# A change to a kernel

A Trainium2 kernel in Tile. Each change is traced through the code before it is run; then its result is given, and at the end why.

## The inputs

From the reference program:

~~~python
kernel_name = 'mk_macaron_d1_jaxref_r4_37a46c'
_drawn_inputs = setup_inputs
def setup_inputs(seed: int=0):
    np.random.seed(seed)
    _w = jnp.asarray
    def _L0_attn_setup():
        import jax, jax.numpy as jnp
        import numpy as np
        H = 16
        def _split_heads(t):
            B, N, D = t.shape
            return t.reshape(B, N, H, D // H).transpose(0, 2, 1, 3)
        key = jax.random.key(seed)
        ks = jax.random.split(key, 9)
        B, N, D = (4, 1024, 256)
        mk = lambda k, shape: jax.random.normal(k, shape, dtype=jnp.float32) * 0.02
        return {'x': jax.random.normal(ks[0], (B, N, D), dtype=jnp.float32), 'Wq': mk(ks[1], (D, D)), 'bq': mk(ks[2], (D,)), 'Wk': mk(ks[3], (D, D)), 'bk': mk(ks[4], (D,)), 'Wv': mk(ks[5], (D, D)), 'bv': mk(ks[6], (D,)), 'Wo': mk(ks[7], (D, D)), 'bo': mk(ks[8], (D,))}
    _L0_attn_in = _L0_attn_setup()
    def _L0_ffn_setup():
        import jax, jax.numpy as jnp
        import numpy as np
        E = 8
        K = 2
        CF = 1.25
        key = jax.random.key(seed)
        kx, kr, kg, ku, kd = jax.random.split(key, 5)
        D, F = (256, 1024)
        x = jax.random.normal(kx, (4, 512, D), dtype=jnp.float32)
        router_w = 0.02 * jax.random.normal(kr, (E, D), dtype=jnp.float32)
        wg = jax.random.normal(kg, (E, D, F), dtype=jnp.float32) / np.sqrt(D)
        wu = jax.random.normal(ku, (E, D, F), dtype=jnp.float32) / np.sqrt(D)
        wd = jax.random.normal(kd, (E, F, D), dtype=jnp.float32) / np.sqrt(F)
        return {'x': x, 'router_w': router_w, 'wg': wg, 'wu': wu, 'wd': wd}
    _L0_ffn_in = _L0_ffn_setup()
    _d = {'L0_attn_x': _L0_attn_in['x'], 'L0_attn_Wq': _L0_attn_in['Wq'], 'L0_attn_bq': _L0_attn_in['bq'], 'L0_attn_Wk': _L0_attn_in['Wk'], 'L0_attn_bk': _L0_attn_in['bk'], 'L0_attn_Wv': _L0_attn_in['Wv'], 'L0_attn_bv': _L0_attn_in['bv'], 'L0_attn_Wo': _L0_attn_in['Wo'], 'L0_attn_bo': _L0_attn_in['bo'], 'L0_ffn_router_w': _L0_ffn_in['router_w'], 'L0_ffn_wg': _L0_ffn_in['wg'], 'L0_ffn_wu': _L0_ffn_in['wu'], 'L0_ffn_wd': _L0_ffn_in['wd']}
    _x0 = _d['L0_attn_x']
    _d['L0_attn_x'] = jax.random.normal(jax.random.fold_in(jax.random.key(seed), 1), (4, 2048, 256), dtype=_x0.dtype)
    del _x0
    return _d
def setup_inputs(seed=0):
    import zlib
    import numpy as np
    out = dict(_drawn_inputs(seed))
    spreads = {}
    factors = {'L0_attn_Wq': 26.057,
     'L0_attn_bq': 200.0,
     'L0_attn_Wv': 8.0,
     'L0_attn_bv': 5.917,
     'L0_attn_Wo': 6.276}
    for name, (base, spread) in spreads.items():
        noise = np.random.default_rng([zlib.crc32(name.encode()), seed]).standard_normal(out[name].shape)
        drawn = base * np.exp(spread * noise) if base else spread * noise
        out[name] = jnp.asarray(drawn.astype(out[name].dtype))
    for name, factor in factors.items():
        out[name] = (out[name] * factor).astype(out[name].dtype)
    return out
~~~

## The kernel

This version passes the check below. Parts that the changes do not touch are left out, as marked.

~~~python
from contextlib import ExitStack
import concourse.bass as bass
import concourse.tile as tile
from concourse import mybir
from concourse.masks import make_identity
# ... lines 6 to 11 stand in the diff
AX = mybir.AxisListType
PSUM = bass.MemoryType.PSUM
DRAM = bass.MemoryType.DRAM
P = 128
H = 16
EPS = 1e-5
QSCALE = (16**0.5) ** (-0.25)
NOWHERE = 8191
# ... lines 20 to 35 left out
):
    nc = tc.nc
    B, N, D = x_in.shape
    E, _, F = wg.shape
    NJ = N // P
    T = B * NJ
    DC = D // P
    FC = F // P
    CAP = max(1, int(1.25 * B * N / E))
    ST = CAP // P
    CH = 4
    W = D + 2 * E
    const = ctx.enter_context(tc.tile_pool(name="const", bufs=1))
# ... lines 49 to 64 stand in the diff
    )
    heads = const.tile([P, P], F32, name="heads")
    nc.gpsimd.affine_select(
        out=heads, in_=ones, compare_op=ALU.is_ge, fill=0.0, base=0,
        pattern=[[-16, P // 16], [0, 16]], channel_multiplier=1,
    )
    nc.gpsimd.affine_select(
        out=heads, in_=heads, compare_op=ALU.is_ge, fill=0.0, base=15,
        pattern=[[16, P // 16], [0, 16]], channel_multiplier=-1,
# ... lines 74 to 103 stand in the diff
                ins.ins,
                other.ins.name,
                mybir.DependencyInfo(mybir.DependencyClass.Sync, mybir.DependencyReason.DATA),
                reason=why,
# ... lines 108 to 243 stand in the diff
    class RowList:
        def __init__(self, e, pool, ppool):
            self.e, self.pool, self.ppool = e, pool, ppool
            self.lo = {}
        def high(self):
            hi = self.pool.tile([P, T, HI], F16, tag="hi", name="hi", bufs=2)
            self.hv = self.pool.tile([P, T, 2, HI], F16, tag="hv", name="hv", bufs=2)
            shape = [P, T, HI]
            nc.vector.tensor_tensor(
# ... lines 253 to 262 stand in the diff
            shape = [P, TG, P]
            nc.vector.tensor_tensor(
                lo, spread(count.unsqueeze(1), shape),
                spread(slot_lo[:, self.e, g * TG : (g + 1) * TG].unsqueeze(2), shape), ALU.is_equal,
            )
            self.lo[g] = lo
        def products(self, g):
            lo = self.lo.pop(g)
            for t in range(g * TG, (g + 1) * TG):
                q = slice(t % Q * 32, t % Q * 32 + 32)
                nc.tensor.matmul(
                    self.ps[q, :], self.hv[:, t, :, :].rearrange("p k i -> p (k i)"), lo[:, t % TG, :],
                    start=(t < Q), stop=(t >= T - Q),
                )
        def end(self):
            sums = self.pool.tile([P, P], F32, tag="sums", name="sums", bufs=2)
            nc.scalar.copy(sums, self.ps)
            self.ps = self.ppool.tile([P, P], F32, tag="ix", name="ixT", bufs=1)
            nc.tensor.transpose(self.ps, sums, ident)
            ixf = self.pool.tile([P, HI], F32, tag="ixf", name="ixf", bufs=2)
            nc.vector.tensor_reduce(ixf, self.ps.rearrange("p (g i) -> p i g", i=HI), AX.X, ALU.add)
# ... lines 284 to 303 stand in the diff
            e, i0, n = chunks[k]
            got[k] = []
            for i in range(i0, i0 + n):
                r = pool.tile([P, W], F32, tag="r", name="r", bufs=14)
                nc.gpsimd.indirect_dma_start(
                    out=r, out_offset=None, in_=src[:, :],
                    in_offset=bass.IndirectOffsetOnAxis(ap=lists[e][:, i : i + 1], axis=0),
                )
                got[k].append(r)
# ... lines 313 to 316 left out
        def turn(k, c):
            if k >= len(chunks):
                return
            n = chunks[k][2]
            if c == 0:
                xTs[k] = pool.tile([P, DC, CH * P], F32, tag="xsT", name="xsT", bufs=2)
            ps = ppool.tile([P, CH * P], F32, tag="tr", name="tr", bufs=1)
# ... lines 324 to 331 stand in the diff
            first.low(g)
            first.products(g)
        lists[0] = first.end()
# ... lines 335 to 348 stand in the diff
                for f in range(FC):
                    fs = slice(f * P, (f + 1) * P)
                    pg = ppool.tile([P, CH * P], F32, tag="pg", name="pg", bufs=2)
# ... lines 352 to 365 left out
                    if f < CH:
                        blank(k + 1, f)
                    if f in (4, 6):
                        turn(k + 1, (f - 4) // 2)
                    if e + 1 < E:
# ... lines 371 to 389 stand in the diff
                    for f in range(FC):
                        nc.tensor.matmul(
                            po, hs[f][:, i * P : (i + 1) * P], wdt[:, f, :], start=(f == 0), stop=(f == FC - 1)
# ... lines 393 to 395 left out
                    ins = nc.gpsimd.indirect_dma_start(
                        out=dst[:, :],
                        out_offset=bass.IndirectOffsetOnAxis(ap=lists[e][:, i0 + i : i0 + i + 1], axis=0),
                        in_=eo, in_offset=None, compute_op=ALU.add,
                    )
                    tc.declare_no_dep(ins.ins, group=f"{name}{e}", reason="an expert's rows are distinct")
                    tc.add_to_no_dep_group(f"{name}{e}", ins.ins)
                    after(ins, sent[e - 1], "the rows' earlier sums")
# ... lines 404 to 410 stand in the diff
        wvx = const.tile([P, DC, D], F32, name="wvx")
        wox = const.tile([P, DC, W1], F32, name="wox")
        bqs = const.tile([P, D], F32, name="bqs")
        bvT = const.tile([P, DC], F32, name="bvT")
        boT = const.tile([P, DC], F32, name="boT")
        box = const.tile([P, W1], F32, name="box")
        mask = const.tile([P, P], F32, name="mask")
        nc.sync.dma_start(out=wqx[:, :, 0:D], in_=wq.rearrange("(c p) e -> p c e", p=P))
        nc.sync.dma_start(out=wvx, in_=wv.rearrange("(c p) e -> p c e", p=P))
        nc.sync.dma_start(out=wox[:, :, 0:D], in_=wo.rearrange("(c p) e -> p c e", p=P))
        nc.sync.dma_start(out=bqs, in_=bq.partition_broadcast(P))
# ... lines 422 to 436 stand in the diff
                    ps[:, c * D + k * P : c * D + (k + 1) * P], wox[:, k, c * P : (c + 1) * P], ident
# ... lines 438 to 444 stand in the diff
                    ps[:, k * E : (k + 1) * E], woT[:, c, k * P : (k + 1) * P], wqx[:, c, D:],
# ... lines 446 to 452 stand in the diff
            nc.tensor.matmul(ps[:, :E], bob, wqx[:, c, D:], start=(c == 0), stop=(c == DC - 1))
        nc.scalar.mul(box[:, D:], ps[:, :E], 1.0 / H)
# ... lines 455 to 467 stand in the diff
            nc.gpsimd.memset(r[:, :, D:], 1.0)
            ring.append(r)
        def stats(t, n):
            for i in range(t, t + n):
# ... lines 472 to 480 stand in the diff
                for c in range(DC):
                    nc.tensor.transpose(ps[:, k, c, :], xw[:, 2 * i + k, c * P : (c + 1) * P], ident)
            xT[i] = pool.tile([P, 2, DC, P], F32, tag="xT", name="xT", bufs=3)
            nc.scalar.copy(xT[i], ps)
        def project(i):
            qp[i] = ppool.tile([P, 2, 2 * D], F32, tag="qp", name="qp", bufs=1)
# ... lines 487 to 521 left out
            ps = ppool.tile([P, DC, 2, P], F32, tag="tr", name="trq", bufs=2)
# ... lines 523 to 529 left out
        def sums(i):
            b, first, last = i // PB, i % PB == 0, i % PB == PB - 1
# ... lines 532 to 540 left out
        parts = {}
# ... lines 542 to 550 left out
            ps = ppool.tile([P, DC, D], F32, tag="tr", name="trg", bufs=2)
# ... lines 552 to 557 left out
        def context_3(b):
            gT = parts[b]
            ps = ppool.tile([P, DC, D], F32, tag="tr", name="ctx", bufs=2)
# ... lines 561 to 567 left out
            for k in range(DC):
                nc.vector.scalar_tensor_tensor(
                    cxT[:, k, :], ps[:, k, 0:P], bvT[:, k : k + 1], mask, ALU.add, ALU.mult
                )
# ... lines 572 to 584 stand in the diff
                        ps[:, k, 0:W1], qT[i][:, c, k, :], mo[i // PB][:, c, :], start=(c == 0), stop=(c == DC - 1)
# ... lines 586 to 613 stand in the diff
                b3 = (i - 3) // PB - 1 if (i - 3) % PB == 0 else -1
# ... lines 615 to 621 stand in the diff
                if has(i):
                    turn_x(i)
                if has(i - 2):
                    share(i - 2)
                if has(i + 1):
# ... lines 627 to 632 left out
                if has(b3, B):
                    context_2(b3)
                if has(i - 1):
                    largest(i - 1)
                if has(i - 3):
                    turn_q(i - 3)
# ... lines 639 to 691 stand in the diff
]
_OUTS = [((4, 2048, 256), "float32")]
def kernel(**inputs):
# ... lines 695 to 701 left out
    for name in _INS:
        a = _np.ascontiguousarray(inputs[name])
        arrays[f"in_{name}_dram"] = a
        args.append(nc.dram_tensor(f"in_{name}_dram", a.shape, _mybir.dt.from_np(a.dtype), kind="ExternalInput").ap())
    for i, (shape, dtype) in enumerate(_OUTS):
        dt = _mybir.dt.from_np(_np.dtype(dtype))
        args.append(nc.dram_tensor(f"out_{i}_dram", shape, dt, kind="ExternalOutput").ap())
# ... lines 709 to 711 left out
    got = tuple(r.results[0][f"out_{i}_dram"] for i in range(len(_OUTS)))
    return got[0]
~~~

## The check

Each version is built for the chip and then run in the instruction-level simulator with its race detector on. The run must end, and the outputs must be finite and agree with the reference within bounds. A version can fail by a data race, a semaphore race, a deadlock, NaN or inf, wrong values, a read of memory that it has not written, or a refusal by the build. The simulator fills memory that was never written with NaN and refuses most reads of bytes that still belong to an earlier tile. Tile gives a tile its slot at its first write; tiles of one tag take their slots in the order in which the code first writes them, while other ready work may be reordered; a deadlock over slots is found when the kernel is built.

## Change 1, to the kernel above

~~~diff
--- before.py
+++ after.py
@@ -6,6 +6,7 @@
 from concourse._compat import with_exitstack
 F32 = mybir.dt.float32
 F16 = mybir.dt.float16
+I16 = mybir.dt.int16
 I32 = mybir.dt.int32
 AF = mybir.ActivationFunctionType
 ALU = mybir.AluOpType
@@ -49,16 +50,18 @@
     dram = ctx.enter_context(tc.tile_pool(name="dram", bufs=1, space=DRAM))
     rows = [dram.tile([B * N, W], F32, name=f"rows{k}") for k in range(2)]
     acc = dram.tile([B * N, D], F32, name="acc")
-    def of_batch(ap, b):
-        return ap[b * N : (b + 1) * N, :].rearrange("(p j) d -> p j d", p=P)
-    x_dram = [x_in[b].rearrange("(p j) d -> p j d", p=P) for b in range(B)]
-    out_dram = [out[b].rearrange("(p j) d -> p j d", p=P) for b in range(B)]
-    out_rows = out.rearrange("b n d -> (b n) d")
+    def tiles_of(ap):
+        return ap.rearrange("(t p) d -> p t d", p=P)
+    x_rows, out_rows = x_in.rearrange("b n d -> (b n) d"), out.rearrange("b n d -> (b n) d")
+    x_tiles, out_tiles, acc_tiles = tiles_of(x_rows), tiles_of(out_rows), tiles_of(acc)
     JL = NJ // 4
+    GT = T // (P // E)
     ident = const.tile([P, P], F32, name="ident")
     make_identity(nc, ident)
     ones = const.tile([P, P], F32, name="ones")
     nc.gpsimd.memset(ones, 1.0)
+    row_of_ones = const.tile([P, GT * P], F32, name="row_of_ones")
+    nc.gpsimd.memset(row_of_ones, 1.0)
     before = const.tile([P, P], F32, name="before")
     nc.gpsimd.affine_select(
         out=before, in_=ones, compare_op=ALU.is_gt, fill=0.0, base=0, pattern=[[1, P]], channel_multiplier=-1
@@ -74,30 +77,26 @@
     )
     rev = const.tile([P, E], F32, name="rev")
     nc.gpsimd.iota(rev, pattern=[[-1, E]], base=E, channel_multiplier=0, allow_small_or_imprecise_dtypes=True)
-    count = const.tile([P, P], F16, name="count")
-    nc.gpsimd.iota(count, pattern=[[1, P]], base=0, channel_multiplier=0, allow_small_or_imprecise_dtypes=True)
-    row_in = const.tile([P, B, NJ], F16, name="row_in")
-    nc.gpsimd.iota(
-        row_in, pattern=[[0, B], [1, NJ]], base=0, channel_multiplier=NJ, allow_small_or_imprecise_dtypes=True
-    )
-    row_of = const.tile([P, B, NJ], F16, name="row_of")
-    nc.gpsimd.iota(
-        row_of, pattern=[[N, B], [0, NJ]], base=0, channel_multiplier=0, allow_small_or_imprecise_dtypes=True
-    )
-    cont = const.tile([P, 2 * E * B, NJ], F32, name="cont")
-    nc.gpsimd.memset(cont, 1.0)
-    nc.gpsimd.memset(cont[:, :, 0:1], 0.0)
-    eps = const.tile([P, 1], F32, name="eps")
-    nc.gpsimd.memset(eps, EPS)
+    count = const.tile([P, P], I16, name="count")
+    nc.gpsimd.iota(count, pattern=[[1, P]], base=0, channel_multiplier=0)
+    row_in = const.tile([P, 1], F32, name="row_in")
+    nc.gpsimd.iota(row_in, pattern=[[0, 1]], base=0, channel_multiplier=1, allow_small_or_imprecise_dtypes=True)
+    row_of = const.tile([P, T], F16, name="row_of")
+    nc.gpsimd.iota(row_of, pattern=[[P, T]], base=0, channel_multiplier=0, allow_small_or_imprecise_dtypes=True)
+    group = const.tile([P, P], F16, name="group")
+    nc.gpsimd.tensor_copy(group, heads)
+    ahead = const.tile([P, P], F16, name="ahead")
+    nc.gpsimd.tensor_tensor(ahead, heads, before, ALU.mult)
+    minus_half = const.tile([P, 1], F32, name="minus_half")
+    nc.gpsimd.memset(minus_half, -0.5)
     wr = const.tile([E, D], F32, name="wr")
     nc.scalar.dma_start(out=wr, in_=router_w)
-    wrT = const.tile([P, DC, E], F32, name="wrT")
+    wrx = const.tile([P, DC, 32], F32, name="wrx")
     mv = const.tile([P, T, 2], F32, name="mv")
     rstd = const.tile([P, T], F32, name="rstd")
     shift = const.tile([P, T], F32, name="shift")
-    logits = const.tile([P, T, E], F32, name="logits")
-    slot_lo = const.tile([P, E, T], F16, name="slot_lo")
-    slot_hi = const.tile([P, E, T], F16, name="slot_hi")
+    slot_lo = const.tile([P, E, T], I16, name="slot_lo")
+    slot_hi = const.tile([P, E, T], I16, name="slot_hi")
     def after(ins, others, why):
         for other in others:
             tc.add_manual_dep(
@@ -108,136 +107,145 @@
             )
     def spread(ap, shape):
         return ap.to_broadcast(shape)
-    def norm_stats(x, b, pool):
-        for j in range(NJ):
-            st = pool.tile([P, 6], F32, tag="st", name="st", bufs=4)
-            nc.vector.bn_stats(st, x[:, j, :])
-            nc.vector.bn_aggr(mv[:, b * NJ + j, :], st)
+    def deviation(var, n, pool, dst):
+        ve = pool.tile([P, NJ], F32, tag="ve", name="ve", bufs=4)
+        nc.gpsimd.tensor_scalar(ve[:, :n], var, EPS, None, ALU.add)
+        nc.gpsimd.tensor_tensor(dst, ve[:, :n], spread(minus_half, [P, n]), ALU.pow)
+    def norm_of_batch(st, b, pool):
         ts = slice(b * NJ, (b + 1) * NJ)
-        sd = pool.tile([P, NJ], F32, tag="sd", name="sd", bufs=2)
-        nc.scalar.activation(sd, mv[:, ts, 1], AF.Sqrt, bias=eps)
-        nc.vector.reciprocal(rstd[:, ts], sd)
-    def normed(x, t, dst):
-        nc.vector.tensor_scalar(
-            dst, x[:, t % NJ, :], mv[:, t, 0:1], rstd[:, t : t + 1], ALU.subtract, ALU.mult
-        )
-    def transposed(src, pool, ppool, bufs=4):
-        ps = ppool.tile([P, DC, P], F32, tag="tr", name="tr")
-        for c in range(DC):
-            nc.tensor.transpose(ps[:, c, :], src[:, c * P : (c + 1) * P], ident)
-        dst = pool.tile([P, DC, P], F32, tag="xT", name="xT", bufs=bufs)
-        nc.scalar.copy(dst, ps)
-        return dst
-    def router_logits(x, xnw, b, pool, ppool):
-        norm_stats(x, b, pool)
-        for t in range(b * NJ, (b + 1) * NJ):
-            normed(x, t, xnw[:, t, 0:D])
-            xT = transposed(xnw[:, t, :], pool, ppool)
-            lg = ppool.tile([P, D], F32, tag="py", name="lg", bufs=2)
-            for c in range(DC):
-                nc.tensor.matmul(lg[:, :E], xT[:, c, :], wrT[:, c, :], start=(c == 0), stop=(c == DC - 1))
-            nc.vector.tensor_copy(logits[:, t, :], lg[:, :E])
-    def route(xnw, to, pool, ppool):
-        full = [P, T, E]
+        me, mo, ve, vo = (st[:, ts, k] for k in (1, 4, 2, 5))
         def new(name):
-            return pool.tile(full, F32, name=name)
-        def per_token(name):
-            return pool.tile([P, T], F32, name=name)
-        def per_expert(name, dtype=F32):
-            return pool.tile([P, E], dtype, name=name)
+            return pool.tile([P, NJ], F32, tag=name, name=name, bufs=2)
+        s, d, v = new("nsum"), new("ndif"), new("nvar")
+        nc.vector.tensor_tensor(d, me, mo, ALU.subtract)
+        nc.vector.tensor_tensor(v, ve, vo, ALU.add)
+        nc.vector.tensor_tensor(d, d, d, ALU.mult)
+        nc.vector.tensor_tensor(s, me, mo, ALU.add)
+        nc.vector.tensor_scalar(v, v, 1.0 / D, None, ALU.mult)
+        nc.vector.scalar_tensor_tensor(v, d, 0.25, v, ALU.mult, ALU.add)
+        deviation(v, NJ, pool, rstd[:, ts])
+        nc.vector.scalar_tensor_tensor(shift[:, ts], s, -0.5, rstd[:, ts], ALU.mult, ALU.mult)
+    def norm_row(xw, t, engine):
+        row, sc, sh = xw[:, t, 0:D], rstd[:, t : t + 1], shift[:, t : t + 1]
+        if engine is nc.scalar:
+            nc.scalar.activation(row, row, AF.Identity, bias=sh, scale=sc)
+        else:
+            engine.tensor_scalar(row, row, sc, sh, ALU.mult, ALU.add)
+    def choose(xw, w, b, pool):
+        ts = slice(b * NJ, (b + 1) * NJ)
+        full = [P, NJ, E]
+        def new(name):
+            return pool.tile(full, F32, tag=name, name=name, bufs=1)
+        def small(name):
+            return pool.tile([P, NJ], F32, tag=name, name=name, bufs=1)
         def tt(o, a, b, op):
             nc.vector.tensor_tensor(o, a, b, op)
         def tok(a):
             return spread(a.unsqueeze(2), full)
-        mx, sm, rs = per_token("mx"), per_token("sm"), per_token("rs")
-        prob, tmp = new("prob"), new("tmp")
-        nc.vector.tensor_reduce(mx, logits, AX.X, ALU.max)
-        tt(prob, logits, tok(mx), ALU.subtract)
-        nc.scalar.activation(prob, prob, AF.Exp)
-        nc.vector.tensor_reduce(sm, prob, AX.X, ALU.add)
+        revs = spread(rev.unsqueeze(1), full)
+        ex, tmp, p0, p1 = new("ex"), new("tmp"), new("p0"), new("p1")
+        mx, rs, b1, sm = small("mx"), small("rs"), small("b1"), small("sm")
+        tt(ex, xw[:, ts, D : D + E], tok(rstd[:, ts]), ALU.mult)
+        yield
+        nc.vector.tensor_reduce(mx, ex, AX.X, ALU.max)
+        tt(ex, ex, tok(mx), ALU.subtract)
+        nc.scalar.activation(ex, ex, AF.Exp)
+        yield
+        nc.vector.scalar_tensor_tensor(tmp, ex, 1.0, revs, ALU.is_equal, ALU.mult)
+        nc.vector.tensor_reduce(mx, tmp, AX.X, ALU.max)
+        yield
+        tt(p0, tmp, tok(mx), ALU.is_equal)
+        nc.vector.tensor_reduce(sm, ex, AX.X, ALU.add)
+        yield
         nc.vector.reciprocal(rs, sm)
-        tt(prob, prob, tok(rs), ALU.mult)
-        revs = spread(rev.unsqueeze(1), full)
-        pick, best = [new(f"pick{k}") for k in range(2)], [per_token(f"best{k}") for k in range(2)]
-        for k in range(2):
-            nc.vector.tensor_reduce(best[k], prob, AX.X, ALU.max)
-            tt(tmp, prob, tok(best[k]), ALU.is_equal)
-            tt(tmp, tmp, revs, ALU.mult)
-            nc.vector.tensor_reduce(mx, tmp, AX.X, ALU.max)
-            tt(pick[k], tmp, tok(mx), ALU.is_equal)
-            if k == 0:
-                nc.vector.scalar_tensor_tensor(prob, pick[0], -2.0, prob, ALU.mult, ALU.add)
-        tt(sm, best[0], best[1], ALU.add)
-        nc.vector.tensor_scalar(sm, sm, 1e-6, None, ALU.add)
-        nc.vector.reciprocal(rs, sm)
-        for k in range(2):
-            tt(best[k], best[k], rs, ALU.mult)
-        efull = [P, E, T]
-        def ex(a):
-            return spread(a.unsqueeze(2), efull)
-        w, etmp = pool.tile(efull, F32, name="w"), pool.tile(efull, F32, name="etmp")
-        tt(pick[0], pick[0], tok(best[0]), ALU.mult)
-        tt(pick[1], pick[1], tok(best[1]), ALU.mult)
-        tt(w, pick[0].rearrange("p t e -> p e t"), pick[1].rearrange("p t e -> p e t"), ALU.add)
-        by_token = w.rearrange("p e t -> p t e")
-        nc.vector.tensor_scalar(xnw[:, :, D : D + E], by_token, 0.5, None, ALU.mult)
-        nc.vector.tensor_scalar(xnw[:, :, D + E :], by_token, 0.0, None, ALU.is_gt)
-        for b in range(B):
-            nc.sync.dma_start(out=of_batch(to, b), in_=xnw[:, b * NJ : (b + 1) * NJ, :])
-        thr, cand, take = per_expert("thr", I32), per_expert("cand", I32), per_expert("take", I32)
-        part = per_expert("part")
+        nc.vector.scalar_tensor_tensor(ex, p0, -2.0, ex, ALU.mult, ALU.add)
+        yield
+        nc.vector.tensor_reduce(b1, ex, AX.X, ALU.max)
+        tt(tmp, ex, tok(b1), ALU.is_equal)
+        yield
+        tt(tmp, tmp, revs, ALU.mult)
+        nc.vector.tensor_reduce(mx, tmp, AX.X, ALU.max)
+        yield
+        tt(p1, tmp, tok(mx), ALU.is_equal)
+        tt(b1, b1, rs, ALU.mult)
+        yield
+        nc.vector.scalar_tensor_tensor(sm, rs, 1e-6, b1, ALU.add, ALU.add)
+        nc.vector.reciprocal(sm, sm)
+        tt(rs, rs, sm, ALU.mult)
+        tt(b1, b1, sm, ALU.mult)
+        yield
+        tt(p0, p0, tok(rs), ALU.mult)
+        tt(p1, p1, tok(b1), ALU.mult)
+        yield
+        tt(p0, p0, p1, ALU.add)
+        nc.vector.tensor_copy(w[:, :, ts].rearrange("p e t -> p t e"), p0)
+        yield
+        nc.vector.tensor_scalar(xw[:, ts, D : D + E], p0, 0.5, None, ALU.mult)
+        nc.vector.tensor_scalar(xw[:, ts, D + E :], p0, 0.0, None, ALU.is_gt)
+    def write_rows(xw, to, b):
+        ts = slice(b * NJ, (b + 1) * NJ)
+        nc.sync.dma_start(out=tiles_of(to)[:, ts, :], in_=xw[:, ts, :])
+    def route(w, pool, ppool):
+        FULL = [P, GT * P]
+        def new(name):
+            return pool.tile(FULL, F32, name=name)
+        def one(name, dtype=F32, n=1):
+            return pool.tile([P, n], dtype, name=name)
+        ps = ppool.tile([P, GT, P], F32, tag="turn", name="turn", bufs=1)
+        by_group = w.rearrange("p e (g r) -> p r (e g)", r=GT)
+        for r in range(GT):
+            nc.tensor.transpose(ps[:, r, :], by_group[:, r, :], ident)
+        wt = new("wt")
+        nc.vector.tensor_copy(wt, ps.rearrange("p r q -> p (r q)"))
+        thr, cand, take = one("thr", I32), one("cand", I32), one("take", I32)
+        part = one("part", F16)
+        above, tie = new("above"), new("tie")
         nc.vector.memset(thr, 0)
         nc.vector.memset(cand, 1 << 29)
         for bit in range(29, -1, -1):
-            tt(etmp, w, ex(cand.bitcast(F32)), ALU.is_ge)
-            nc.vector.tensor_reduce(part, etmp, AX.X, ALU.add)
-            ps = ppool.tile([P, 2 * E * B], F32, tag="cnt", name="reach", bufs=2)
-            nc.tensor.matmul(ps[:, :E], ones, part, start=True, stop=True)
-            nc.vector.tensor_scalar(take, ps[:, :E], float(CAP), float(1 << bit), ALU.is_ge, ALU.mult)
+            nc.vector.tensor_scalar(
+                above, wt, cand.bitcast(F32), 0.0, ALU.is_ge, ALU.add, accum_out=part
+            )
+            cnt = ppool.tile([P, 4], F32, tag="cnt", name="reach", bufs=1)
+            nc.tensor.matmul(cnt[:, :1], group, part, start=True, stop=True)
+            nc.vector.tensor_scalar(take, cnt[:, :1], float(CAP), float(1 << bit), ALU.is_ge, ALU.mult)
             if bit:
                 nc.vector.scalar_tensor_tensor(
                     cand, thr, 1 << (bit - 1), take, ALU.bitwise_or, ALU.bitwise_or
                 )
-            tt(thr, thr, take, ALU.bitwise_or)
-        thr_f = ex(thr.bitcast(F32))
-        masks = pool.tile([P, 2, E, T], F32, name="masks")
-        above, tie = masks[:, 0], masks[:, 1]
-        S = pool.tile([P, 2, E, T], F32, name="S")
-        tot = pool.tile([P, 2 * E, B], F32, name="tot")
-        cross = pool.tile([P, 2 * E, B], F32, name="cross")
-        need = per_expert("need")
-        tt(above, w, thr_f, ALU.is_gt)
-        tt(tie, w, thr_f, ALU.is_equal)
-        nc.vector.tensor_tensor_scan(
-            S.rearrange("p m e t -> p (m e t)"), cont.rearrange("p g j -> p (g j)"),
-            masks.rearrange("p m e t -> p (m e t)"), 0.0, ALU.mult, ALU.add,
+            nc.vector.tensor_tensor(thr, thr, take, ALU.bitwise_or)
+        thr_f = thr.bitcast(F32)
+        parts = one("parts", F16, 2)
+        nc.vector.tensor_scalar(above, wt, thr_f, 0.0, ALU.is_gt, ALU.add, accum_out=parts[:, 0:1])
+        nc.vector.tensor_scalar(tie, wt, thr_f, 0.0, ALU.is_equal, ALU.add, accum_out=parts[:, 1:2])
+        cnt = ppool.tile([P, 4], F32, tag="cnt", name="all", bufs=1)
+        nc.tensor.matmul(cnt[:, 0:1], group, parts[:, 0:1], start=True, stop=True)
+        nc.tensor.matmul(cnt[:, 1:3], ahead, parts, start=True, stop=True)
+        Sa, St = new("Sa"), new("St")
+        nc.vector.tensor_tensor_scan(St, row_of_ones, tie, 0.0, ALU.mult, ALU.add)
+        nums = one("nums", n=4)
+        need, off_a, off_t, need_t = (nums[:, k : k + 1] for k in range(4))
+        nc.vector.tensor_scalar(need, cnt[:, 0:1], -1.0, float(CAP), ALU.mult, ALU.add)
+        nc.vector.tensor_copy(nums[:, 1:3], cnt[:, 1:3])
+        nc.vector.tensor_tensor(need_t, need, off_t, ALU.subtract)
+        nc.vector.tensor_tensor_scan(Sa, row_of_ones, above, 0.0, ALU.mult, ALU.add)
+        nc.vector.scalar_tensor_tensor(tie, St, need_t, tie, ALU.is_le, ALU.mult)
+        nc.gpsimd.tensor_tensor(above, above, tie, ALU.add)
+        nc.vector.tensor_scalar(St, St, off_t, need, ALU.add, ALU.min)
+        nc.vector.scalar_tensor_tensor(Sa, Sa, off_a, St, ALU.add, ALU.add)
+        nc.vector.scalar_tensor_tensor(Sa, Sa, float(-1 - NOWHERE), above, ALU.add, ALU.mult)
+        ps = ppool.tile([P, GT, P], F32, tag="turn", name="back", bufs=1)
+        for r in range(GT):
+            nc.tensor.transpose(ps[:, r, :], Sa[:, r * P : (r + 1) * P], ident)
+        slot = pool.tile([P, E * T], I16, name="slot")
+        nc.vector.tensor_scalar(
+            slot.rearrange("p (q r) -> p q r", r=GT), ps.rearrange("p r q -> p q r"),
+            float(NOWHERE), None, ALU.add,
         )
-        by_run = S.rearrange("p m e (b j) -> p (m e b) j", b=B)
-        nc.vector.tensor_copy(tot, by_run[:, :, NJ - 1].rearrange("p (g b) -> p g b", b=B))
-        nc.vector.memset(cross, 0.0)
-        for b in range(1, B):
-            tt(cross[:, :, b], cross[:, :, b - 1], tot[:, :, b - 1], ALU.add)
-        nc.vector.tensor_reduce(part, tot[:, 0:E, :], AX.X, ALU.add)
-        ps = ppool.tile([P, 2 * E * B], F32, tag="cnt", name="all", bufs=2)
-        nc.tensor.matmul(ps[:, :E], ones, part, start=True, stop=True)
-        nc.vector.tensor_scalar(need, ps[:, :E], -1.0, float(CAP), ALU.mult, ALU.add)
-        ps = ppool.tile([P, 2 * E * B], F32, tag="cnt", name="ahead", bufs=2)
-        nc.tensor.matmul(ps, before, tot.rearrange("p g b -> p (g b)"), start=True, stop=False)
-        nc.tensor.matmul(ps, ones, cross.rearrange("p g b -> p (g b)"), start=False, stop=True)
-        tt(by_run, by_run, spread(ps.unsqueeze(2), [P, 2 * E * B, NJ]), ALU.add)
-        tt(etmp, S[:, 1], ex(need), ALU.is_le)
-        tt(tie, tie, etmp, ALU.mult)
-        tt(above, above, tie, ALU.add)
-        tt(S[:, 1], S[:, 1], ex(need), ALU.min)
-        tt(S[:, 0], S[:, 0], S[:, 1], ALU.add)
-        slot = pool.tile(efull, I32, name="slot")
-        half = pool.tile(efull, I32, name="half")
-        nc.vector.scalar_tensor_tensor(etmp, S[:, 0], float(-1 - NOWHERE), above, ALU.add, ALU.mult)
-        nc.vector.tensor_scalar(slot, etmp, float(NOWHERE), None, ALU.add)
-        nc.vector.tensor_scalar(half, slot, 7, None, ALU.logical_shift_right)
-        nc.vector.tensor_copy(slot_hi, half)
-        nc.vector.tensor_scalar(half, slot, P - 1, None, ALU.bitwise_and)
-        nc.vector.tensor_copy(slot_lo, half)
+        nc.vector.tensor_scalar(
+            slot_hi.rearrange("p e t -> p (e t)"), slot, 7, None, ALU.logical_shift_right
+        )
+        nc.vector.tensor_scalar(slot_lo.rearrange("p e t -> p (e t)"), slot, P - 1, None, ALU.bitwise_and)
     TG = 8
     Q = P // 32
     HI = 32 // 2
@@ -253,10 +261,8 @@
                 hi, spread(count[:, :HI].unsqueeze(1), shape),
                 spread(slot_hi[:, self.e, :].unsqueeze(2), shape), ALU.is_equal,
             )
-            for k, val in enumerate((row_in, row_of)):
-                nc.vector.tensor_tensor(
-                    self.hv[:, :, k, :], hi, spread(val.rearrange("p b j -> p (b j)").unsqueeze(2), shape), ALU.mult
-                )
+            nc.vector.tensor_scalar(self.hv[:, :, 0, :], hi, row_in, None, ALU.mult)
+            nc.vector.tensor_tensor(self.hv[:, :, 1, :], hi, spread(row_of.unsqueeze(2), shape), ALU.mult)
             self.ps = self.ppool.tile([P, P], F32, tag="ix", name="ix", bufs=1)
         def low(self, g):
             lo = self.pool.tile([P, TG, P], F16, tag="lo", name="lo", bufs=4)
@@ -284,20 +290,21 @@
             ix = self.pool.tile([P, HI], I32, tag="ixs", name="ixs", bufs=3)
             nc.vector.tensor_copy(ix, ixf)
             return ix
-    def experts(name, src, dst, wait_for, wpool, pool, ppool):
-        chunks = [(e, i0, min(CH, ST - i0)) for e in range(E) for i0 in range(0, ST, CH)]
-        weights, lists, got, xTs = {}, {}, {}, {}
+    def load_expert(e, wpool, weights):
+        if e >= E:
+            return
+        wgt = wpool.tile([P, DC, F], F32, tag="wgt", name="wgt")
+        wut = wpool.tile([P, DC, F], F32, tag="wut", name="wut")
+        wdt = wpool.tile([P, FC, D], F32, tag="wdt", name="wdt")
+        nc.sync.dma_start(out=wgt, in_=wg[e].rearrange("(c p) f -> p c f", p=P))
+        nc.sync.dma_start(out=wut, in_=wu[e].rearrange("(c p) f -> p c f", p=P))
+        nc.sync.dma_start(out=wdt, in_=wd[e].rearrange("(f p) d -> p f d", p=P))
+        weights[e] = wgt, wut, wdt
+    def experts(name, src, dst, wait_for, weights, wpool, pool, ppool):
+        SIZES = [ST % CH] * (ST % CH > 0) + [CH] * (ST // CH)
+        chunks = [(e, sum(SIZES[:k]), n) for e in range(E) for k, n in enumerate(SIZES)]
+        lists, got, xTs = {}, {}, {}
         sent = {-1: list(wait_for)}
-        def load(e):
-            if e >= E:
-                return
-            wgt = wpool.tile([P, DC, F], F32, tag="wgt", name="wgt")
-            wut = wpool.tile([P, DC, F], F32, tag="wut", name="wut")
-            wdt = wpool.tile([P, FC, D], F32, tag="wdt", name="wdt")
-            nc.sync.dma_start(out=wgt, in_=wg[e].rearrange("(c p) f -> p c f", p=P))
-            nc.sync.dma_start(out=wut, in_=wu[e].rearrange("(c p) f -> p c f", p=P))
-            nc.sync.dma_start(out=wdt, in_=wd[e].rearrange("(f p) d -> p f d", p=P))
-            weights[e] = wgt, wut, wdt
         def gather(k):
             if k >= len(chunks):
                 return
@@ -324,8 +331,6 @@
             for i in range(n):
                 nc.tensor.transpose(ps[:, i * P : (i + 1) * P], got[k][i][:, c * P : (c + 1) * P], ident)
             nc.vector.tensor_copy(xTs[k][:, c, : n * P], ps[:, : n * P])
-        load(0)
-        load(1)
         first = RowList(0, pool, ppool)
         first.high()
         for g in range(T // TG):
@@ -335,14 +340,14 @@
         gather(0)
         gather(1)
         with tc.manual_schedule(engines={mybir.EngineType.PE, mybir.EngineType.DVE, mybir.EngineType.Activation}):
-            for i in range(CH):
+            for i in range(chunks[0][2]):
                 blank(0, i)
             for c in range(DC):
                 turn(0, c)
             for k, (e, i0, n) in enumerate(chunks):
                 wgt, wut, wdt = weights[e]
                 xT = xTs.pop(k)
-                step = i0 // CH
+                step = k % len(SIZES)
                 if step == 0 and e + 1 < E:
                     following = RowList(e + 1, pool, ppool)
                 hs = []
@@ -371,19 +376,18 @@
                         if step == 0:
                             if f == 0:
                                 following.high()
+                            elif f % 2 == 0:
+                                following.low(f // 2 - 1)
+                            if f == FC - 1:
+                                following.products(0)
+                        elif step == 1:
+                            if f < 5:
+                                following.low(f + 3)
+                            if f + 1 < FC:
+                                following.products(f + 1)
                             else:
-                                following.low(f - 1)
-                            if f >= 3:
-                                following.products(f - 3)
-                        elif step == 1:
-                            if f == 0:
-                                following.low(FC - 1)
-                            if f in (1, 2, 3):
-                                following.products(f + FC - 4)
-                            if f == 5:
                                 lists[e + 1] = following.end()
-                    if f == 6:
-                        gather(k + 2)
+                gather(k + 2)
                 for i in range(n):
                     bank = ppool.tile([P, 2, D], F32, tag="po", name="po", bufs=2)
                     po = bank[:, 0, :]
@@ -404,7 +408,7 @@
                     sent.setdefault(e, []).append(ins)
                 del got[k]
                 if i0 + n == ST:
-                    load(e + 2)
+                    load_expert(e + 2, wpool, weights)
     W1 = D + E
     def attention_weights(pool, ppool):
         wqx = const.tile([P, DC, W1], F32, name="wqx")
@@ -422,15 +426,15 @@
         nc.sync.dma_start(out=bvT, in_=bv.rearrange("(c p) -> p c", p=P))
         nc.sync.dma_start(out=boT, in_=bo.rearrange("(c p) -> p c", p=P))
         nc.sync.dma_start(out=box[:, 0:D], in_=bo.partition_broadcast(P))
-        nc.gpsimd.tensor_copy(wqx[:, :, D:], wrT)
-        for w, n in ((wqx, W1), (wvx, D)):
-            ps = ppool.tile([P, 2 * D], F32, tag="prep", name="means", bufs=1)
+        nc.gpsimd.tensor_copy(wqx[:, :, D:], wrx[:, :, :E])
+        for w in (wqx[:, :, 0:D], wvx):
+            ps = ppool.tile([P, 2 * D], F32, tag="turn", name="means", bufs=1)
             for c in range(DC):
-                nc.tensor.matmul(ps[:, :n], ones, w[:, c, :], start=(c == 0), stop=(c == DC - 1))
-            mean = pool.tile([P, W1], F32, tag="mean", name="mean", bufs=2)
-            nc.scalar.mul(mean[:, :n], ps[:, :n], 1.0 / D)
-            nc.gpsimd.tensor_tensor(w, w, spread(mean[:, :n].unsqueeze(1), [P, DC, n]), ALU.subtract)
-        ps = ppool.tile([P, 2 * D], F32, tag="prep", name="woT", bufs=1)
+                nc.tensor.matmul(ps[:, :D], ones, w[:, c, :], start=(c == 0), stop=(c == DC - 1))
+            mean = pool.tile([P, D], F32, tag="mean", name="mean", bufs=2)
+            nc.scalar.mul(mean, ps[:, :D], 1.0 / D)
+            nc.gpsimd.tensor_tensor(w, w, spread(mean.unsqueeze(1), [P, DC, D]), ALU.subtract)
+        ps = ppool.tile([P, 2 * D], F32, tag="turn", name="woT", bufs=1)
         for c in range(DC):
             for k in range(DC):
                 nc.tensor.transpose(
@@ -438,7 +442,7 @@
                 )
         woT = pool.tile([P, DC, D], F32, name="woT")
         nc.scalar.copy(woT, ps.rearrange("p (c e) -> p c e", c=DC))
-        ps = ppool.tile([P, 2 * D], F32, tag="prep", name="wor", bufs=1)
+        ps = ppool.tile([P, 2 * D], F32, tag="turn", name="wor", bufs=1)
         for k in range(DC):
             for c in range(DC):
                 nc.tensor.matmul(
@@ -446,7 +450,7 @@
                     start=(c == 0), stop=(c == DC - 1),
                 )
         nc.scalar.copy(wox[:, :, D:], ps[:, : DC * E].rearrange("p (k e) -> p k e", k=DC))
-        ps = ppool.tile([P, 2 * D], F32, tag="prep", name="bor", bufs=1)
+        ps = ppool.tile([P, 2 * D], F32, tag="turn", name="bor", bufs=1)
         for c in range(DC):
             bob = pool.tile([P, P], F32, tag="bob", name="bob", bufs=2)
             nc.scalar.mul(bob, ones, boT[:, c : c + 1])
@@ -455,13 +459,12 @@
         nc.gpsimd.tensor_scalar(box[:, 0:D], box[:, 0:D], 1.0 / H, None, ALU.mult)
         nc.gpsimd.tensor_scalar(mask, heads, QSCALE * QSCALE, None, ALU.mult)
         return wqx, wvx, wox, bqs, bvT, box, mask
-    def attention(xw, weights, pool, ppool):
+    def attention(xw, w, to, weights, pool, ppool):
         wqx, wvx, wox, bqs, bvT, box, mask = weights
         PB = NJ // 2
         NP = T // 2
         xT, qp, qs, zs, eks, qT, mo, pcs = {}, {}, {}, {}, {}, {}, {}, {}
-        minus_half = pool.tile([P, 1], F32, name="minus_half")
-        nc.gpsimd.memset(minus_half, -0.5)
+        st3 = pool.tile([P, T, 6], F32, name="st3")
         ring = []
         for k in range(4):
             r = pool.tile([P, 2, D + 1], F32, name=f"xs{k}")
@@ -472,9 +475,7 @@
                 st = pool.tile([P, 6], F32, tag="st", name="st", bufs=4)
                 nc.vector.bn_stats(st, xw[:, i, 0:D])
                 nc.vector.bn_aggr(mv[:, i, :], st)
-            ve = pool.tile([P, 2], F32, tag="ve", name="ve", bufs=4)
-            nc.gpsimd.tensor_scalar(ve, mv[:, t : t + n, 1], EPS, None, ALU.add)
-            nc.gpsimd.tensor_tensor(rstd[:, t : t + n], ve, spread(minus_half, [P, n]), ALU.pow)
+            deviation(mv[:, t : t + n, 1], n, pool, rstd[:, t : t + n])
         def turn_x(i):
             ps = ppool.tile([P, 2, DC, P], F32, tag="tr", name="trx", bufs=2)
             for k in range(2):
@@ -572,13 +573,15 @@
             parts[b] = cxT
         def context_4(b):
             cxT = parts.pop(b)
-            ps = ppool.tile([P, 2, 2 * D], F32, tag="py", name="mops", bufs=1)
+            tag = "qp" if b == B - 1 else "py"
+            ps = ppool.tile([P, 2, 2 * D], F32, tag=tag, name="mops", bufs=1)
             for k in range(DC):
                 nc.tensor.matmul(ps[:, k, 0:W1], cxT[:, k, :], wox[:, k, :], start=True, stop=True)
             mo[b] = pool.tile([P, DC, W1], F32, tag="mo", name="mo", bufs=2)
             nc.vector.tensor_tensor(mo[b], ps[:, :, 0:W1], spread(box.unsqueeze(1), [P, DC, W1]), ALU.add)
         def add_y(i):
-            ps = ppool.tile([P, 2, 2 * D], F32, tag="py", name="py", bufs=1)
+            tag = "qp" if i >= NP - PB and i % 2 else "py"
+            ps = ppool.tile([P, 2, 2 * D], F32, tag=tag, name="py", bufs=1)
             for k in range(2):
                 for c in range(DC):
                     nc.tensor.matmul(
@@ -586,28 +589,39 @@
                     )
             del qT[i]
             return ps
+        choosing = []
         def take_y(i, ps):
             xs = xw[:, 2 * i : 2 * i + 2, 0:W1]
             nc.vector.tensor_tensor(xs, xs, ps[:, :, 0:W1], ALU.add)
-            stats(2 * i, 2)
-            b, j = 2 * i // NJ, 2 * i % NJ
-            if j % JL == 2:
-                at = j - 2
-                stored.append(
-                    nc.sync.dma_start(
-                        out=out_dram[b][:, at : at + JL, :], in_=xw[:, b * NJ + at : b * NJ + at + JL, 0:D]
-                    )
-                )
+            for t in (2 * i, 2 * i + 1):
+                nc.vector.bn_stats(st3[:, t, :], xw[:, t, 0:D])
+            t = 2 * i + 2 - JL
+            if t % JL == 0:
+                stored.append(nc.sync.dma_start(out=out_tiles[:, t : t + JL, :], in_=xw[:, t : t + JL, 0:D]))
             if i % PB == PB - 1:
-                ts = slice(b * NJ, (b + 1) * NJ)
-                nc.vector.tensor_tensor(
-                    logits[:, ts, :], xw[:, ts, D:W1], spread(rstd[:, ts].unsqueeze(2), [P, NJ, E]), ALU.mult
-                )
+                b = i // PB
+                norm_of_batch(st3, b, pool)
+                choosing.append((b, choose(xw, w, b, pool), [b * NJ + j for j in range(NJ)]))
+        def choose_on(n, m):
+            while choosing and n:
+                b, steps, tiles = choosing[0]
+                while n:
+                    n -= 1
+                    if next(steps, 0) == 0:
+                        steps = None
+                        break
+                for t in tiles[:m]:
+                    norm_row(xw, t, nc.scalar)
+                del tiles[:m]
+                if steps is None:
+                    for k, t in enumerate(tiles):
+                        norm_row(xw, t, nc.gpsimd if k % 2 else nc.scalar)
+                    write_rows(xw, to, b)
+                    choosing.pop(0)
         def has(i, n=NP):
             return 0 <= i < n
         LAST = NP + PB + 4
-        engines = {mybir.EngineType.PE, mybir.EngineType.DVE, mybir.EngineType.Activation, mybir.EngineType.Pool}
-        with tc.manual_schedule(engines=engines):
+        with tc.manual_schedule(engines=ENGINES):
             stats(0, 2)
             for i in range(LAST):
                 y = i - PB - 4
@@ -615,7 +629,7 @@
                 b4 = (i - 4) // PB - 1 if (i - 4) % PB == 0 else -1
                 if has(b3, B):
                     context_1(b3)
-                if has(b4, B):
+                if has(b4, B - 1):
                     context_4(b4)
                 if has(i - 2):
                     exp(i - 2)
@@ -639,53 +653,127 @@
                 ps = add_y(y) if has(y) else None
                 if has(b3, B):
                     context_3(b3)
+                if b3 == B - 1:
+                    context_4(b3)
                 if has(i - 3):
                     sums(i - 3)
+                if i < LAST - PB:
+                    choose_on(2, 2)
                 if has(y):
                     take_y(y, ps)
-    def norm_rows(xw, b):
-        for t in range(b * NJ, (b + 1) * NJ):
-            nc.scalar.activation(
-                xw[:, t, 0:D], xw[:, t, 0:D], AF.Identity, bias=shift[:, t : t + 1], scale=rstd[:, t : t + 1]
+            while choosing:
+                choose_on(1, 0)
+    def first_router(xw, w, to, pool, ppool):
+        NQ = T // 4
+        st = pool.tile([P, T, 6], F32, name="st")
+        xT, lT, choosing = {}, {}, []
+        def turn(q):
+            ps = ppool.tile([P, DC, 4 * P], F32, tag="tr", name="tr", bufs=2)
+            xT[q] = pool.tile([P, DC, 4 * P], F32, tag="xT", name="xT", bufs=2)
+            for c in range(DC):
+                for k in range(4):
+                    nc.tensor.transpose(
+                        ps[:, c, k * P : (k + 1) * P], xw[:, 4 * q + k, c * P : (c + 1) * P], ident
+                    )
+                nc.scalar.copy(xT[q][:, c, :], ps[:, c, :])
+        def logits(q):
+            ps = ppool.tile([P, P], F32, tag="lg", name="lg", bufs=1)
+            for c in range(DC):
+                for k in range(4):
+                    nc.tensor.matmul(
+                        ps[32 * k : 32 * k + 32, :], wrx[:, c, :], xT[q][:, c, k * P : (k + 1) * P],
+                        start=(c == 0), stop=(c == DC - 1),
+                    )
+            del xT[q]
+            lT[q] = pool.tile([P, P], F32, tag="lT", name="lT", bufs=2)
+            nc.scalar.copy(lT[q], ps)
+        def back(q):
+            ps = ppool.tile([P, P], F32, tag="lb", name="lb", bufs=1)
+            nc.tensor.transpose(ps, lT.pop(q), ident)
+            nc.vector.tensor_copy(
+                xw[:, 4 * q : 4 * q + 4, D : D + E], ps.rearrange("p (k m) -> p k m", k=4)[:, :, :E]
             )
+        def stats(q):
+            for t in range(4 * q, 4 * q + 4):
+                nc.vector.bn_stats(st[:, t, :], xw[:, t, 0:D])
+        def choose_on(n):
+            if not choosing:
+                return
+            b, steps, tiles = choosing[0]
+            for _ in range(n):
+                if next(steps, 0) == 0:
+                    steps = None
+                    break
+            for k, t in enumerate(tiles[:4] if steps else tiles):
+                norm_row(xw, t, nc.gpsimd if k % 2 else nc.scalar)
+            del tiles[:4]
+            if steps is None:
+                write_rows(xw, to, b)
+                choosing.pop(0)
+        for q in range(NQ + 2):
+            if q < NQ:
+                turn(q)
+                stats(q)
+            if 0 <= q - 1 < NQ:
+                logits(q - 1)
+            choose_on(4)
+            if q >= 2:
+                back(q - 2)
+                if (q - 2) % JL == JL - 1:
+                    b = (q - 2) // JL
+                    norm_of_batch(st, b, pool)
+                    choosing.append((b, choose(xw, w, b, pool), [b * NJ + j for j in range(NJ)]))
+        while choosing:
+            choose_on(4)
+    ENGINES = {mybir.EngineType.PE, mybir.EngineType.DVE, mybir.EngineType.Activation, mybir.EngineType.Pool}
     with tc.tile_pool(name="w1", bufs=2) as wpool:
+        weights = {}
         with tc.tile_pool(name="r1", bufs=1) as pool, tc.tile_pool(name="r1p", bufs=2, space=PSUM) as ppool:
-            xnw = pool.tile([P, T, W], F32, name="xnw")
-            for b in range(B):
-                x = pool.tile([P, NJ, D], F32, tag="x", name="x", bufs=2)
-                for s in range(0, NJ, JL):
-                    nc.sync.dma_start(out=x[:, s : s + JL, :], in_=x_dram[b][:, s : s + JL, :])
-                if b == 0:
-                    ps = ppool.tile([P, DC, P], F32, tag="tr", name="tr")
-                    for c in range(DC):
-                        nc.tensor.transpose(ps[:, c, :E], wr[:, c * P : (c + 1) * P], ident[:E, :E])
-                    nc.vector.tensor_copy(wrT, ps[:, :, :E])
-                router_logits(x, xnw, b, pool, ppool)
+            xw = pool.tile([P, T, W], F32, name="xw")
+            w = pool.tile([P, E, T], F32, name="w")
+            for t in range(0, T, JL):
+                nc.sync.dma_start(out=xw[:, t : t + JL, 0:D], in_=x_tiles[:, t : t + JL, :])
+            load_expert(0, wpool, weights)
+            with tc.manual_schedule(engines=ENGINES):
+                nc.gpsimd.memset(wrx, 0.0)
+                ps = ppool.tile([P, DC, P], F32, tag="turn", name="wrT", bufs=1)
+                for c in range(DC):
+                    nc.tensor.transpose(ps[:, c, :E], wr[:, c * P : (c + 1) * P], ident[:E, :E])
+                wrT = pool.tile([P, DC, E], F32, name="wrT")
+                nc.vector.tensor_copy(wrT, ps[:, :, :E])
+                ps = ppool.tile([P, DC, P], F32, tag="turn", name="means", bufs=1)
+                for c in range(DC):
+                    nc.tensor.matmul(ps[:, 0, :E], ones, wrT[:, c, :], start=(c == 0), stop=(c == DC - 1))
+                mean = pool.tile([P, E], F32, name="wr_mean")
+                nc.vector.tensor_scalar(mean, ps[:, 0, :E], 1.0 / D, None, ALU.mult)
+                nc.vector.tensor_tensor(
+                    wrx[:, :, :E], wrT, spread(mean.unsqueeze(1), [P, DC, E]), ALU.subtract
+                )
+                first_router(xw, w, rows[0], pool, ppool)
             att_weights = attention_weights(pool, ppool)
-            route(xnw, rows[0], pool, ppool)
+            route(w, pool, ppool)
         for b in range(B):
-            nc.scalar.dma_start(out=acc[b * N : (b + 1) * N, :], in_=x_in[b])
+            nc.sync.dma_start(out=acc[b * N : (b + 1) * N, :], in_=x_in[b])
+        load_expert(1, wpool, weights)
         with tc.tile_pool(name="f1", bufs=1) as pool, tc.tile_pool(name="f1p", bufs=2, space=PSUM) as ppool:
-            experts("first", rows[0], acc, [], wpool, pool, ppool)
+            experts("first", rows[0], acc, [], weights, wpool, pool, ppool)
     stored = []
     kept = tc.alloc_tile_pool(name="kept", bufs=1, side="right")
     xw = kept.tile([P, T, W], F32, name="xw")
+    w = kept.tile([P, E, T], F32, name="w")
     with tc.tile_pool(name="at", bufs=1) as pool, tc.tile_pool(name="atp", bufs=1, space=PSUM) as ppool:
-        for b in range(B):
-            for s in range(0, NJ, JL):
-                t = b * NJ + s
-                nc.sync.dma_start(out=xw[:, t : t + JL, 0:D], in_=of_batch(acc, b)[:, s : s + JL, :])
-        attention(xw, att_weights, pool, ppool)
+        for t in range(0, T, JL):
+            nc.sync.dma_start(out=xw[:, t : t + JL, 0:D], in_=acc_tiles[:, t : t + JL, :])
+        attention(xw, w, rows[1], att_weights, pool, ppool)
     with tc.tile_pool(name="w2", bufs=2) as wpool:
+        weights = {}
+        for e in range(2):
+            load_expert(e, wpool, weights)
         with tc.tile_pool(name="r2", bufs=1) as pool, tc.tile_pool(name="r2p", bufs=2, space=PSUM) as ppool:
-            nc.gpsimd.tensor_tensor(shift, mv[:, :, 0], rstd, ALU.mult)
-            nc.gpsimd.tensor_scalar(shift, shift, -1.0, None, ALU.mult)
-            for b in range(B):
-                norm_rows(xw, b)
-            route(xw, rows[1], pool, ppool)
+            route(w, pool, ppool)
         kept.release()
         with tc.tile_pool(name="f2", bufs=1) as pool, tc.tile_pool(name="f2p", bufs=2, space=PSUM) as ppool:
-            experts("second", rows[1], out_rows, stored, wpool, pool, ppool)
+            experts("second", rows[1], out_rows, stored, weights, wpool, pool, ppool)
 _INS = [
     "L0_attn_x", "L0_attn_Wq", "L0_attn_bq", "L0_attn_Wv", "L0_attn_bv", "L0_attn_Wo", "L0_attn_bo",
     "L0_ffn_router_w", "L0_ffn_wg", "L0_ffn_wu", "L0_ffn_wd",
~~~

### Trace

1. Hunks in order.
   - Dtype `I16`.
   - Token layout: `(t p)` views replace per-batch `(p j)` views; `GT`, `row_of_ones`.
   - Constants: `count` I16, `row_in` [P,1], `row_of` [P,T], `group`/`ahead` F16, `minus_half`, `wrx`, slots I16.
   - `norm_of_batch`, `norm_row`, `choose`, `write_rows`, and a `route` that works on transposed weights (PSUM tags `turn`, `cnt`).
   - `RowList.high`: new row values.
   - `load_expert` moved out; `SIZES` and the chunk order; schedule of `low`/`products`; `gather(k + 2)` after the f loop.
   - `attention_weights`: `turn` tag, centring split.
   - Attention: `st3`, some tiles to tag `qp`, `choose_on`.
   - `first_router` (tags `tr`, `lg`, `lb`); driver and pools.

2. Constants: T=64, NJ=16, E=8, CAP=1280, ST=10, DC=2, FC=8, W=272, JL=4, and GT=64//16=4.

3. Layout. Tile t, partition p holds row 128t+p. `row_in` gives p and `row_of` gives 128t, at most 8064. That is 63 times a power of two, exact in F16. `end` adds the two halves, so the list holds 128t+p, which is what `tiles_of(to)[:, ts, :]` writes. The views agree.

4. Is the transposed order right? `"p e (g r) -> p r (e g)"` has e stride 64 and g stride 4, so (e g) is one axis of 128 with step 4. After the transposes, partition q=16e+g holds at r*128+p the token 512g+128r+p, in ascending token order. `heads` has 16x16 diagonal blocks, one per expert. `ahead[p,i]` is set for p<i within the block, so matmul gives the counts of earlier groups. Correct.

5. Threshold search. `accum_out=part` counts at most 512, exact in F16. `group` and `part` are both F16, and the product accumulates in fp32 PSUM. `take` becomes the bit as before. Two `start=True` matmuls share the `cnt` bank at columns 0 and 1:3. The second clears bits but not data, by the Trainium skill's PSUM page, and nothing accumulates later. Values hold.

6. Could the builder refuse an F16 `accum_out`? The earlier count went through an F32 `tensor_reduce`, and no printed line grants low precision. The Trainium skill does not say that an accumulator output must be F32. Lines 20 to 35 are left out. The same doubt covers `iota` into I16 `count` without the "small" flag. Both stay open as build risks.

7. Ranks. Both scans run before `tie` and `above` are changed. A tie stays where `St <= need - off_t`; then `St=min(St+off_t, need)` and `Sa+off_a+St` is the inclusive rank. `(Sa-8192)*above+8191` gives rank-1, or 8191 elsewhere. 8191 fits I16; its high part is 63, outside 0..15. The back transpose puts q*4+r = 64e+t, the order of `slot_hi`. The integer shift and mask act on nonnegative 16-bit values; raw-bit mode handles 16-bit streams.

8. PSUM of `r1p`: `tr` is [2,512] F32, two banks, times 2 = 4; `lg` 1, `lb` 1, `cnt` 1, `turn` 2 KiB 1. The sum is 8 banks, exactly full. SBUF: `xw` is 69,632 B, the old 32 KiB `x` ring goes and w1 stays 48 KiB; the new route tiles are 2 KiB each. No growth near a limit is visible.

9. `first_router`, q=0: `turn(0)`, stats. q=1: `turn(1)`, `logits(0)`. q=2: `turn(2)` needs the `xT` slot of 0, whose last reader `logits(0)` is earlier in code. `lT` has two slots; `back(q-2)` frees one before it is needed again. The last trips q=16, 17 drain logits(15), back(14) and back(15). Every slot's release precedes its next first write in program order, so the manual order has no cycle.
   Logits land at `32k:32k+32`, one quadrant per k, so each c=0 start clears only its own quadrant. The zeros of `wrx` columns 8..31 come from the memset.

10. Who writes the `xw` columns before `write_rows`? 0:D by DMA, D:D+E by `back`, and then both weight blocks by the final step of `choose`. The generator has 11 yields, so call 12 returns 0. With `choose_on(4)` that is the third call, after two calls normed 8 tiles; the third norms the remaining 8 and writes. No unwritten byte is sent.

11. Statistics. bn_stats columns 1, 4 are taken as means and 2, 5 as summed squares. (M2e+M2o)/256 + d²/4 is the variance and `-0.5*s*rstd` the shift. The bn_stats layout is not in the Trainium skill; `mv` used aggregation. The formula fits a two-half record of six values, which the size 6 suggests. Logits use centred `wrx`, so only rstd is applied; `wqx[:, :, D:]` copies the centred weights and is rightly skipped by the new centring loop.
    `choose` relies on exp(0)=1; the Trainium skill's ScalarE page says ±0 takes a special result. With 1 as the top value, `sm=(rs+1e-6)+b1` equals the old denominator.

12. Experts: SIZES=[2,4,4], starts 0, 2, 6. Step 0: high, low(0..2) at f=2,4,6, products(0) at f=7. Step 1: f=0 low(3), products(1); f=4 low(7), products(5); f=6 products(7); f=7 `end`. At most four `lo` are live, matching bufs=4. `gather(k + 2)` from step 1 reads `lists[e+1]`, now set just before it. Live gathered tiles are at most 12 of 14. `blank(k + 1, f)` for a two-tile chunk has left-out lines, but short chunks existed before at the end of an expert.

13. Attention tail. PB=8, NP=32. `context_4(3)` runs at i=35 on tag `qp`; the last `project` is for pair 31, before that. `mo[3]` takes `mo[1]`'s slot, last read by add_y(15). add_y(24) at i=36 finds `mo[3]`. Odd y from 25 uses `qp`, each drained by `take_y` in the same trip. No slot cycle.

14. Does in-place `norm_row` destroy raw rows still needed? The store of `out_tiles[:, t : t + JL, :]` is issued at odd i with t=2i-2, and covers all 16 tiles of a batch before that batch is chosen; Tile orders the overwrite after that read. The scatters still follow `stored` through `after`. `choose_on(2, 2)` ends a batch in six trips; batches 2 and 3 run in the final loop, in order on single-buffer tags.
    Those tags (`mx`, `sm`, `ex`, ...) share the attention pool with lines 487 to 521, which are left out; a clash cannot be judged.

15. `w` of the second round lives in `kept`, written in attention and read by `route` before `kept.release()`. `load_expert(1)` precedes `experts`, which reads weights 0 and 1. Closed.

16. Weighing: no race, unwritten read or slot cycle appears. What remains is a build refusal over F16 `accum_out`, I16 iota, or a tag clash, none shown by a printed line. The riskiest new access is the in-place norm of `xw` against the store and row write, closed by Tile's tracking of the tile. The forecast is a pass, with refusal by the build next.

Verdict before the run: it passes the check (chance of passing: 70 in 100).

### Result

The version passed the check. It also gave the right result on a Trainium2 chip.

## Why change 1 passed

A near version deadlocked:

~~~text
DeadlockException: Deadlock detected!
Tile mops_7722 (needed by I-7723, InstMatmult from kernel.py::578) is waiting for a slot of tag 'py' of pool 'atp' (bufs=1); all of that tag's slots are held by py_7709.
If the tiles on a line above must be live at the same time, raise bufs= for their tag or give some of them another tag.
  line 796, in kernel: with _tile.TileContext(nc) as tc:
~~~

From that version to this one:

~~~diff
--- before.py
+++ after.py
@@ -574,5 +574,6 @@
         def context_4(b):
             cxT = parts.pop(b)
-            ps = ppool.tile([P, 2, 2 * D], F32, tag="py", name="mops", bufs=1)
+            tag = "qp" if b == B - 1 else "py"
+            ps = ppool.tile([P, 2, 2 * D], F32, tag=tag, name="mops", bufs=1)
             for k in range(DC):
                 nc.tensor.matmul(ps[:, k, 0:W1], cxT[:, k, :], wox[:, k, :], start=True, stop=True)
~~~

The fragile place is the last batch in `attention`. With B=4 and PB=8, `b3 == B - 1` holds at i=35, where y = 35-8-4 = 23. `add_y(23)` takes tag `py`, because 23 is below NP-PB = 24. The same trip then calls `context_4(3)`, and only afterwards `take_y(23, ps)`, which reads that tile.

In the near version `mops` also asked for `py`, which has one slot. Under `tc.manual_schedule` its matmul could not start until the slot was free, and the read that frees it stands later in the order. The message says this: `mops` waits for tag `py`, "all of that tag's slots are held by py_7709". That tile is likely the one from `add_y(23)`.

`tag = "qp" if b == B - 1 else "py"` gives the last `mops` the slot that `project` used, whose last pair is 31. Earlier batches call `context_4(b4)` at the top of a trip, before that trip's `add_y`, so `py` is free there.

The deciding rule, that a one-slot tag cannot serve two tiles when the first one's release is scheduled after the second's first write, comes from the message and the code's order.

The trace in hindsight. Step 13 decided it: it puts `context_4(3)` at i=35 "on tag `qp`" and finds "No slot cycle". It does not say that `py` is held there by y=23 until `take_y`, which is why the tag matters; step 16 names the in-place norm as riskiest instead.

Step 12 gives loose bounds: "At most four `lo` are live, matching bufs=4" recounts to three, and "at most 12 of 14" to 10 (2+4+4). Neither bound is broken. Step 8's "2 KiB each" holds only for the five full tiles `wt`, `above`, `tie`, `Sa` and `St`; `slot` holds 512 two-byte values, 1 KiB, and the other new `route` tiles are smaller, so its budget is still safe.

Step 13's claim on the last `project` and step 14's on tag names rest on left-out lines. The pass settles step 6's doubts over F16 `accum_out` and I16 `iota`, and step 14's possible tag clash.

To carry over. When a change moves a stage between a PSUM tile's writer and its reader under a manual schedule, list which one-slot tags are still held at that point, and check that the moved stage's tile takes another tag.
